# A change to a kernel

A Trainium2 kernel in raw Bass. Each change is traced through the code before it is run; then its result is given, and at the end why.

## The inputs

From the reference program:

~~~python
kernel_name = 'mk_adaln_ffn_d2_seqx_r8_5d3135'
~~~

The reference program's inputs, by name, type and shape:

~~~text
x: float32 [128, 32, 512]
cond_128: float32 [128, 128]
fside_S_0: float32 [32]
L0_cond_W0: float32 [128, 128]
L0_cond_b0: float32 [128]
L0_cond_W1: float32 [128, 128]
L0_cond_b1: float32 [128]
L0_cond_W2: float32 [128, 8]
L0_cond_b2: float32 [8]
L0_cond_weight: float32 [8, 32, 32, 1]
L0_cond_bias_k: float32 [8, 32]
L0_ffn_W_base: float32 [512, 512]
L0_ffn_b_base: float32 [512]
L0_ffn_enc0: float32 [32, 512]
L0_ffn_enc1: float32 [8, 512]
L0_ffn_coefs0: float32 [3, 512, 32]
L0_ffn_coefs1: float32 [3, 512, 8]
L0_ffn_mask0: bool [3, 512, 32]
L0_ffn_mask1: bool [3, 512, 8]
L1_cond_weight: float32 [32, 8, 9]
L1_cond_c_weight: float32 [32, 128]
L1_ffn_w1: float32 [1376, 512]
L1_ffn_w2: float32 [512, 1376]
L1_ffn_w3: float32 [1376, 512]
~~~

## The kernel

This version passes the check below.

~~~python
import concourse.bass as bass
from concourse import mybir
from contextlib import ExitStack
FP32 = mybir.dt.float32
BF16 = mybir.dt.bfloat16
FP32R = mybir.dt.float32r
ALU = mybir.AluOpType
ACT = mybir.ActivationFunctionType
AX = mybir.AxisListType
P = 128
BATCH, CH, H = 128, 32, 512
PH = 4
Q = H // PH
TB = P // CH
TILES = BATCH // TB
KATT = 8
EXPERTS = 3
RANK = 40
GROUPS, TAPS = 4, 9
GC = CH // GROUPS
SLOTS = TAPS + 2 * (PH - 1)
HID = 1376
HK = (HID + P - 1) // P
HL = HID - (HK - 1) * P
CHUNKS = [(0, 464), (464, 464), (928, 448)]
NC = len(CHUNKS)
CW = 464
EGROUPS = [(0, 4), (4, 8), (8, HK)]
COND_OPS = 3 * P + KATT + CH + 2
COND_ROWS = H + CH + KATT
EPS = 1e-5
MAGIC = 12582912.0
U1 = 4
WEFF_BANKS = (2, 3, 6, 4)
STAGE0 = 21
def build(nc, x, cond_ops, cond_rows, expert_ops, wbT, enc, coefs, masks, fT, convw, fw1, fw3, fw2, out):
    ctx = ExitStack()
    with ctx:
        def sb(name, shape, dt):
            return ctx.enter_context(nc.sbuf_tensor(name, shape, dt))
        def sem(name):
            return ctx.enter_context(nc.semaphore(name))
        x1_all = sb("x1_all", [P, TILES, H], FP32)
        zq_all = sb("zq_all", [P, TILES, PH, P], BF16)
        up_q = [sb(f"up_q{n}", [P, PH, HID], BF16) for n in range(2)]
        down_q = sb("down_q", [P, HK, H], BF16)
        step = sb("step", [P, TILES], FP32)
        ident = sb("ident", [P, P], FP32)
        identb = sb("identb", [P, P], BF16)
        wsum = sb("wsum", [P, 3, 2], FP32)
        wtot = sb("wtot", [P, 3, 2], FP32)
        wmean = sb("wmean", [P, 3], FP32)
        whalf = sb("whalf", [P, 2, 3], FP32)
        REGION = 9664
        region = sb("region", [P, REGION], FP32)
        used = [0]
        def cut(n):
            used[0] += n
            assert used[0] <= REGION, used[0]
            return region[:, used[0] - n:used[0]]
        mixw = cut(TILES * P).rearrange("p (t c) -> p t c", t=TILES)
        neg = cut(HID // 2).bitcast(BF16)
        xs = cut(U1 * H).rearrange("p (s r q) -> p s r q", s=U1, r=PH)
        rows6 = cut(TILES * P // 2).bitcast(BF16)
        toep = cut(SLOTS * CH).rearrange("p (s c) -> p s c", s=SLOTS)
        used[0] = 0
        gate = cut(2 * HID).rearrange("p (s n) -> p s n", s=2)
        g = cut(2 * HID).rearrange("p (s n) -> p s n", s=2)
        gmag = cut(HID)
        gq = cut(HID).bitcast(BF16).rearrange("p (s n) -> p s n", s=2)
        hT = cut(HK * P).bitcast(BF16).rearrange("p (s k c) -> p s k c", s=2, k=HK)
        weff = [sb(f"weff{n}", [P, PH, H], FP32R) for n in range(2)]
        yT = [[sb(f"yT{s}_{n}", [P, PH, P], FP32R) for n in range(2)] for s in range(2)]
        x1p = [sb(f"x1p{s}", [P, TB, Q + 2], FP32) for s in range(2)]
        zmax = sb("zmax", [P, P], FP32)
        mraw = sb("mraw", [P, 1], FP32)
        step1 = sb("step1", [P, 1], FP32)
        scale = sb("scale", [P, 2], FP32)
        srep = sb("srep", [P, P], FP32)
        zs = sb("zs", [P, PH, P], FP32)
        ft_sb = x1_all[:, 0:4, :]
        wb_sb = x1_all[:, 4:8, :]
        cf_sb = x1_all[:, 9, 0:EXPERTS * PH * RANK].rearrange("p (e n) -> p e n", e=EXPERTS)
        mcf = x1_all[:, 8, 0:EXPERTS * PH * RANK].rearrange("p (e n) -> p e n", e=EXPERTS)
        cfs = x1_all[:, 10, 0:2 * PH * RANK].rearrange("p (a n) -> p a n", a=2)
        mk_sb = x1_all[:, 15, H // 2:H // 2 + EXPERTS * PH * RANK // 4].bitcast(mybir.dt.uint8).rearrange("p (e n) -> p e n", e=EXPERTS)
        co_sb = x1_all[:, 12, 0:COND_OPS]
        cond_sb, w0_sb, w1c_sb = (co_sb[:, n * P:(n + 1) * P] for n in range(3))
        w2c_sb = co_sb[:, 3 * P:3 * P + KATT]
        cw_sb = co_sb[:, 3 * P + KATT:3 * P + KATT + CH]
        b0_sb = co_sb[:, COND_OPS - 2:COND_OPS - 1]
        b1_sb = co_sb[:, COND_OPS - 1:COND_OPS]
        h1_sb = x1_all[:, 13, 0:128]
        h2_sb = x1_all[:, 13, 128:256]
        nmax = x1_all[:, 13, 298:299]
        esum = x1_all[:, 13, 299:300]
        einv = x1_all[:, 13, 300:301]
        e_sb = x1_all[:, 13, 304:312]
        att = x1_all[:, 13, 312:320]
        ones1 = x1_all[0:1, 13, 384:512]
        cr_sb = x1_all[0:1, 17:19, :].rearrange("p a n -> p (a n)")[:, 0:COND_ROWS]
        bb_sb, fs_sb, b2_sb = cr_sb[:, 0:H], cr_sb[:, H:H + CH], cr_sb[:, H + CH:COND_ROWS]
        enc_sb = x1_all[0:RANK, 14, :]
        g_sb = x1_all[0:RANK, 11, :]
        attT = x1_all[0:KATT, 16, 0:BATCH]
        eo_sb = zq_all[0:KATT, 8:13, :, :].rearrange("p t r c -> p (t r c)").bitcast(FP32)[:, 0:CH * CH + CH]
        kw_sb = eo_sb[:, 0:CH * CH]
        bk_sb = eo_sb[:, CH * CH:CH * CH + CH]
        cbv = x1_all[:, 16, 192:256]
        cbr = x1_all[:, 16, 256:384].rearrange("p (a n) -> p a n", a=2)
        cbs = x1_all[:, 16, 384:480].bitcast(BF16).rearrange("p (k a n) -> p k a n", k=3, a=2)
        bbr = x1_all[0:1, 19:20, :]
        bbs = x1_all[0:1, 20, :].bitcast(BF16)[:, 0:H]
        bbs2 = x1_all[0:1, 20, :].bitcast(BF16)[:, H:2 * H]
        bbs3 = x1_all[0:1, 15, :].bitcast(BF16)
        bb3 = sb("bb3", [P, H], BF16)
        sel = sb("sel", [P, 2, P], BF16)
        stage = x1_all[:, STAGE0:TILES, :].rearrange("p t n -> p (t n)")[:, 0:PH * HID]
        stage2 = x1_all[:, STAGE0:TILES, :].rearrange("p t n -> p (t n)")[:, 0:HK * H]
        ps = ctx.enter_context(nc.psum_tensor("ps", [P, 8, 512], FP32))
        gT = ps[:, 4:7, 0:4 * P // 2].bitcast(BF16)
        ld_cond = sem("ld_cond")
        ld_coef = sem("ld_coef")
        ld_fold = sem("ld_fold")
        ld_wb = sem("ld_wb")
        ld_rows1 = sem("ld_rows1")
        ld_exp = sem("ld_exp")
        ld_conv = sem("ld_conv")
        ld_rows = sem("ld_rows")
        consts = sem("consts")
        zeroed = sem("zeroed")
        dve0 = sem("dve0")
        h1_mm, h1_act, h2_mm, h2_act = sem("h1_mm"), sem("h1_act"), sem("h2_mm"), sem("h2_act")
        ctx_mm, logit_mm, exp_act = sem("ctx_mm"), sem("logit_mm"), sem("exp_act")
        attT_mm, aggb_mm, aggw_mm = sem("attT_mm"), sem("aggb_mm"), sem("aggw_mm")
        nmax_done, att_done, attT_done, cb_done = sem("nmax_done"), sem("att_done"), sem("attT_done"), sem("cb_done")
        bb_done, cfs_done, g_mm, g_ev = sem("bb_done"), sem("cfs_done"), sem("g_mm"), sem("g_ev")
        weff_sum, weff_high = sem("weff_sum"), sem("weff_high")
        weff_mm, weff_ev, mix_ev, ctx_ev = sem("weff_mm"), sem("weff_ev"), sem("mix_ev"), sem("ctx_ev")
        ld_w = sem("ld_w")
        w_abs = sem("w_abs")
        pool0 = sem("pool0")
        w_half = sem("w_half")
        w_sign = sem("w_sign")
        w_above = sem("w_above")
        w_free = sem("w_free")
        x_loaded = [sem(f"x_loaded{s}") for s in range(U1)]
        shuffled = [sem(f"shuffled{s}") for s in range(2)]
        yhigh_done = sem("yhigh_done")
        yT_mm, yT_ev = sem("yT_mm"), sem("yT_ev")
        x1_mm, x1_done = sem("x1_mm"), sem("x1_done")
        z_mm, zmax_done, zmaxT_mm = sem("z_mm"), sem("zmax_done"), sem("zmaxT_mm")
        mixw_zeroed = sem("mixw_zeroed")
        mraw_done, step_done, scale_done = sem("mraw_done"), sem("step_done"), sem("scale_done")
        srep_mm, srep_done, zs_done, zq_done = sem("srep_mm"), sem("srep_done"), sem("zs_done"), sem("zq_done")
        steps_kept = sem("steps_kept")
        gpart_done = sem("gpart_done")
        rowdeq_done = sem("rowdeq_done")
        up_mm, gate_done, g_done = sem("up_mm"), sem("gate_done"), sem("g_done")
        gmax_done, gstep_done, gscale_done, gdeq_done = sem("gmax_done"), sem("gstep_done"), sem("gscale_done"), sem("gdeq_done")
        gmag_done, gq_done, hT_mm, hT_done = sem("gmag_done"), sem("gq_done"), sem("hT_mm"), sem("hT_done")
        down_mm, y_done, stored = sem("down_mm"), sem("y_done"), sem("stored")
        rowdeq = sb("rowdeq", [P, 2, 2], FP32)
        gmax = sb("gmax", [P, NC], FP32)
        gst = sb("gst", [P, 2, 4], FP32)
        def weight_parts(w):
            if w < 2:
                return [(P, stage[:, r * HID:(r + 1) * HID], up_q[w][:, r, :], HID) for r in range(PH)]
            parts = [(P, stage2[:, 2 * c * H:2 * (c + 1) * H],
                      down_q[:, 2 * c:2 * c + 2, :].rearrange("p k n -> p (k n)"), 2 * H)
                     for c in range((HK - 1) // 2)]
            return parts + [(HL, stage2[0:HL, (HK - 1) * H:HK * H], down_q[0:HL, HK - 1, :], H)]
        def mix_copy(copy, oq, j):
            src = ps[CH * oq:CH * oq + CH, 0:2, :].rearrange("p k n -> p (k n)").rearrange(
                "p (g t j) -> p g t j", t=TILES, j=TB)[:, :, :, j]
            dst = mixw[CH * j:CH * j + CH, :, j * CH + oq:(j + 1) * CH:4].rearrange("p t g -> p g t")
            return copy(dst, src)
        block = ctx.enter_context(nc.Block())
        @block.sync
        def _(sp):
            sp.dma_start(co_sb, cond_ops).then_inc(ld_cond, 16)
            sp.dma_start(cr_sb, cond_rows).then_inc(ld_rows1, 16)
            sp.dma_start(eo_sb, expert_ops).then_inc(ld_exp, 16)
            sp.dma_start(cf_sb, coefs).then_inc(ld_coef, 16)
            sp.dma_start(mk_sb, masks).then_inc(ld_coef, 16)
            sp.dma_start(xs[:, 0], x[0]).then_inc(x_loaded[0], 16)
            sp.dma_start(ft_sb, fT).then_inc(ld_fold, 16)
            sp.dma_start(enc_sb, enc).then_inc(ld_fold, 16)
            sp.dma_start(wb_sb, wbT).then_inc(ld_wb, 16)
            for t in range(1, U1):
                sp.dma_start(xs[:, t], x[t]).then_inc(x_loaded[t], 16)
            sp.wait_ge(zeroed, 1)
            for r in range(PH):
                for gr in range(GROUPS):
                    p0 = gr * GC * PH + r
                    sp.dma_start(toep[p0:p0 + (GC - 1) * PH + 1:PH, PH - 1 + r:PH - 1 + r + TAPS, gr * GC:(gr + 1) * GC],
                                 convw[gr]).then_inc(ld_conv, 16)
            sp.wait_ge(bb_done, 1)
            for k, part in enumerate((bbs, bbs2, bbs3[:, 0:H])):
                sp.dma_start(bb3[k:k + 1, :], part).then_inc(ld_rows, 16)
            sp.wait_ge(cb_done, 1)
            for a in range(2):
                for k in range(3):
                    sp.dma_start(rows6[3 * a + k:3 * a + k + 1, :].rearrange("p (b o) -> p b o", b=BATCH),
                                 cbs[:, k, a, :]).then_inc(ld_rows, 16)
            def shuffle(k, u):
                d = 2 + u
                s, tile = d % 2, 4 * k + d
                sp.wait_ge(x1_done, tile + 1)
                for b in range(TB):
                    sp.dma_start(x1p[s][:, b, 1:Q + 1],
                                 x1_all[b * CH:(b + 1) * CH, tile, :]).then_inc(shuffled[s], 16)
                if not (isinstance(k, int) and tile + U1 >= TILES):
                    sp.dma_start(xs[:, d % U1], x[tile + U1]).then_inc(x_loaded[d % U1], 16)
            shuffle(0, -2)
            shuffle(0, -1)
            with sp.Fori(0, 6) as k:
                for u in range(U1):
                    shuffle(k, u)
            for u in range(6):
                shuffle(6, u)
            with sp.Fori(0, TILES) as t:
                sp.wait_ge(y_done, t + 1)
                sp.dma_start(out[t], x1_all[:, t, :]).then_inc(stored, 16)
            sp.wait_ge(stored, 16 * TILES)
        @block.gpsimd
        def _(pool):
            n = [0]
            def link(ins):
                n[0] += 1
                ins.then_inc(pool0, 1)
                pool.wait_ge(pool0, n[0])
            nc.gpsimd.memset(ones1, 1.0)
            link(nc.gpsimd.memset(ident[:], 0.0))
            link(nc.gpsimd.affine_select(out=ident[:], in_=ident[:], compare_op=ALU.not_equal, fill=1.0,
                                         base=0, pattern=[[-1, P]], channel_multiplier=1))
            nc.gpsimd.nop().then_inc(consts, 1)
            nc.gpsimd.memset(bb3[:], 0.0)
            nc.gpsimd.memset(rows6.bitcast(FP32), 0.0)
            nc.gpsimd.memset(toep, 0.0)
            link(nc.gpsimd.memset(sel[:], 0.0))
            nc.gpsimd.memset(sel[0:3, 0, :], 1.0)
            link(nc.gpsimd.memset(sel[0:6, 1, :], 1.0))
            nc.gpsimd.memset(sel[0:3, 1, :], 0.0)
            nc.gpsimd.tensor_copy(identb[:], ident[:])
            nc.gpsimd.memset(x1p[0][:], 0.0)
            nc.gpsimd.memset(x1p[1][:], 0.0)
            link(nc.gpsimd.memset(wsum[:], 0.0))
            nc.gpsimd.nop().then_inc(zeroed, 1)
            above = 0
            for w in range(3):
                pool.wait_ge(w_abs, 2 * (w + 1))
                link(nc.gpsimd.partition_all_reduce(wtot[:, w, :], wsum[:, w, :], P, bass.bass_isa.ReduceOp.add))
                link(nc.gpsimd.tensor_tensor(wmean[:, w:w + 1], wtot[:, w, 0:1], wtot[:, w, 1:2], ALU.add))
                link(nc.gpsimd.tensor_scalar(wmean[:, w:w + 1], wmean[:, w:w + 1], 1.0 / (H * HID), EPS,
                                             ALU.mult, ALU.max))
                link(nc.gpsimd.tensor_scalar(whalf[:, 0, w:w + 1], wmean[:, w:w + 1], 0.5, None, ALU.mult))
                link(nc.gpsimd.tensor_scalar(whalf[:, 1, w:w + 1], wmean[:, w:w + 1], -0.5, None, ALU.mult))
                nc.gpsimd.nop().then_inc(w_half, 1)
                for rows, src, dst, width in weight_parts(w):
                    link(nc.gpsimd.tensor_scalar(neg[0:rows, 0:width], src, whalf[0:rows, 1, w:w + 1], None, ALU.is_lt))
                    above += 1
                    pool.wait_ge(w_above, above)
                    link(nc.gpsimd.tensor_tensor(dst, dst, neg[0:rows, 0:width], ALU.subtract))
                nc.gpsimd.nop().then_inc(w_free, 1)
        @block.scalar
        def _(act):
            def weight_load(w):
                src = (fw1, fw3, fw2)[w]
                if w < 2:
                    for r in range(PH):
                        act.dma_start(stage[:, r * HID:(r + 1) * HID], src[:, r, :]).then_inc(ld_w, 16)
                else:
                    full = (HK - 1) * P
                    act.dma_start(stage2[:, 0:(HK - 1) * H].rearrange("p (k n) -> p k n", n=H),
                                  src[0:full, :].rearrange("(k p) n -> p k n", p=P)).then_inc(ld_w, 16)
                    act.dma_start(stage2[0:HL, (HK - 1) * H:HK * H], src[full:HID, :]).then_inc(ld_w, 16)
            def weight_sum(w):
                if w < 2:
                    act.wait_ge(ld_w, 16 * PH * (w + 1))
                    nc.scalar.activation(up_q[w][:].rearrange("p r n -> p (r n)"), stage, ACT.Abs,
                                         accum_out=wsum[:, w, 0:1]).then_inc(w_abs, 2)
                else:
                    act.wait_ge(ld_w, 16 * (2 * PH + 2))
                    nc.scalar.activation(down_q[:, 0:HK - 1, :].rearrange("p k n -> p (k n)"),
                                         stage2[:, 0:(HK - 1) * H], ACT.Abs, accum_out=wsum[:, 2, 0:1]).then_inc(w_abs, 1)
                    nc.scalar.activation(down_q[0:HL, HK - 1, :], stage2[0:HL, (HK - 1) * H:HK * H], ACT.Abs,
                                         accum_out=wsum[0:HL, 2, 1:2]).then_inc(w_abs, 1)
            def weight_signs(w):
                act.wait_ge(w_half, w + 1)
                for rows, src, dst, width in weight_parts(w):
                    nc.scalar.activation(dst, src, ACT.Sign, bias=whalf[0:rows, 1, w:w + 1]).then_inc(w_sign, 1)
                    signs[0] += 1
                    act.wait_ge(w_sign, signs[0])
                    nc.scalar.activation(dst, dst, ACT.Relu).then_inc(w_above, 1)
            signs = [0]
            act.wait_ge(ld_cond, 16)
            act.wait_ge(h1_mm, 1)
            nc.scalar.activation(h1_sb, ps[:, 6, 0:BATCH], ACT.Gelu, bias=b0_sb).then_inc(h1_act, 1)
            act.wait_ge(h2_mm, 1)
            nc.scalar.activation(h2_sb, ps[:, 6, 128:256], ACT.Gelu, bias=b1_sb).then_inc(h2_act, 1)
            act.wait_ge(nmax_done, 1)
            nc.scalar.activation(e_sb, ps[:, 7, 0:KATT], ACT.Exp, bias=nmax, accum_out=esum).then_inc(exp_act, 1)
            weight_load(0)
            act.wait_ge(mixw_zeroed, 1)
            act.wait_ge(aggw_mm, 1)
            for oq in (2, 3):
                for j in range(TB):
                    mix_copy(nc.scalar.copy, oq, j).then_inc(mix_ev, 1)
            for r in range(PH):
                act.wait_ge(weff_sum, r + 1)
                nc.scalar.copy(weff[0][:, r, :], wb_sb[:, r, :]).then_inc(weff_high, 1)
            act.wait_ge(zeroed, 1)
            weight_sum(0)
            for w in range(3):
                weight_signs(w)
                if w < 2:
                    act.wait_ge(w_free, w + 1)
                    weight_load(w + 1)
                    weight_sum(w + 1)
            def silu(k, u, c):
                t = 2 * k + u
                c0, width = CHUNKS[c]
                bank = 2 * ((NC * u + c) % 2)
                act.wait_ge(up_mm, NC * t + c + 1)
                if c == 0:
                    act.wait_ge(rowdeq_done, t + 1)
                nc.scalar.activation(gate[:, u, c0:c0 + width], ps[:, bank, 0:width], ACT.Silu,
                                     scale=rowdeq[:, u, 0:1]).then_inc(gate_done, 1)
            def evacuate(k, u):
                t = 2 * k + u
                s = u % 2
                for e, (k0, k1) in enumerate(EGROUPS):
                    act.wait_ge(hT_mm, NC * t + e + 1)
                    if e == 0 and not (isinstance(k, int) and t < 2):
                        act.wait_ge(down_mm, t - 1)
                    rows = [(P, k0, k1)] if k1 < HK else [(P, k0, k1 - 1), (HL, k1 - 1, k1)]
                    for p, a, b in rows:
                        ins = nc.scalar.copy(hT[0:p, s, a:b, :].rearrange("p k c -> p (k c)"),
                                             gT[0:p, e, (a - k0) * P:(b - k0) * P])
                    ins.then_inc(hT_done, 1)
            def act_step(k, u, first=False):
                silu(k, u, 0)
                silu(k, u, 1)
                if not first:
                    evacuate(*((k, 0) if u else (k - 1, 1)))
                silu(k, u, 2)
            act_step(0, 0, first=True)
            act_step(0, 1)
            with act.Fori(1, TILES // 2) as k:
                act_step(k, 0)
                act_step(k, 1)
            evacuate(TILES // 2 - 1, 1)
        @block.vector
        def _(dve):
            n = [0]
            def link(ins):
                n[0] += 1
                ins.then_inc(dve0, 1)
                dve.wait_ge(dve0, n[0])
            V = nc.vector
            def evac_y(k, d):
                t = 4 * k + d
                high, low = (yT[d % 2][n][:].rearrange("p r c -> p (r c)") for n in range(2))
                dve.wait_ge(yT_mm, t + 1)
                V.tensor_copy(high, ps[:, d % 2, :]).then_inc(yhigh_done, 1)
                dve.wait_ge(yhigh_done, t + 1)
                V.tensor_tensor(low, ps[:, d % 2, :], high.bitcast(FP32), ALU.subtract).then_inc(yT_ev, 1)
            V.memset(mixw, 0.0).then_inc(mixw_zeroed, 1)
            dve.wait_ge(ld_coef, 32)
            link(V.tensor_tensor(mcf, cf_sb, mk_sb, ALU.mult))
            link(V.tensor_tensor(cfs[:, 1, :], mcf[:, 0, :], mcf[:, 1, :], ALU.add))
            V.tensor_tensor(cfs[:, 0, :], cfs[:, 1, :], mcf[:, 2, :], ALU.add).then_inc(cfs_done, 1)
            dve.wait_ge(logit_mm, 1)
            V.tensor_reduce(nmax, ps[:, 7, 0:KATT], AX.X, ALU.max, negate=True).then_inc(nmax_done, 1)
            dve.wait_ge(exp_act, 1)
            link(V.reciprocal(einv, esum))
            V.tensor_scalar(att, e_sb, einv, None, ALU.mult).then_inc(att_done, 1)
            dve.wait_ge(attT_mm, 1)
            V.tensor_copy(attT, ps[0:KATT, 7, 128:256]).then_inc(attT_done, 1)
            dve.wait_ge(aggb_mm, 1)
            link(V.tensor_copy(cbv, ps[:, 5, 0:2 * CH]))
            v = cbv.rearrange("p (a n) -> p a n", a=2)
            link(V.tensor_copy(cbs[:, 0], v))
            link(V.tensor_tensor(cbr[:, :, 0:CH], v, cbs[:, 0], ALU.subtract))
            link(V.tensor_copy(cbs[:, 1], cbr[:, :, 0:CH]))
            link(V.tensor_tensor(cbr[:, :, CH:2 * CH], cbr[:, :, 0:CH], cbs[:, 1], ALU.subtract))
            V.tensor_copy(cbs[:, 2], cbr[:, :, CH:2 * CH]).then_inc(cb_done, 1)
            dve.wait_ge(mixw_zeroed, 1)
            dve.wait_ge(aggw_mm, 1)
            for oq in (0, 1):
                for j in range(TB):
                    mix_copy(V.tensor_copy, oq, j).then_inc(mix_ev, 1)
            dve.wait_ge(ld_rows1, 16)
            link(V.tensor_copy(bbs, bb_sb))
            link(V.tensor_tensor(bbr[:, 0, :], bb_sb, bbs, ALU.subtract))
            link(V.tensor_copy(bbs2, bbr[:, 0, :]))
            link(V.tensor_tensor(bbr[:, 0, :], bbr[:, 0, :], bbs2, ALU.subtract))
            V.tensor_copy(bbs3[:, 0:H], bbr[:, 0, :]).then_inc(bb_done, 1)
            dve.wait_ge(g_mm, 1)
            V.tensor_copy(g_sb, ps[0:RANK, 4, :]).then_inc(g_ev, 1)
            dve.wait_ge(ld_wb, 16)
            for r in range(PH):
                dve.wait_ge(weff_mm, r + 1)
                V.tensor_tensor(wb_sb[:, r, :], ps[:, WEFF_BANKS[r], :], wb_sb[:, r, :], ALU.add).then_inc(weff_sum, 1)
            evac_y(0, 0)
            for r in range(PH):
                dve.wait_ge(weff_high, r + 1)
                V.tensor_tensor(weff[1][:, r, :], wb_sb[:, r, :], weff[0][:, r, :].bitcast(FP32),
                                ALU.subtract).then_inc(weff_ev, 1)
            dve.wait_ge(ld_rows, 16 * 9)
            def absmax_z(k, d):
                t = 4 * k + d
                dve.wait_ge(z_mm, t + 1)
                V.tensor_reduce(zmax[:].rearrange("p (b c) -> p b c", b=TB),
                                ps[:, 4 + d % 2, :].rearrange("p (b r c) -> p b c r", b=TB, r=PH),
                                AX.X, ALU.max, apply_absolute_value=True).then_inc(zmax_done, 1)
            def row_scale(k, d):
                t = 4 * k + d
                dve.wait_ge(zmaxT_mm, t + 1)
                V.tensor_reduce(mraw[:], ps[:, 6 + d % 2, 0:P], AX.X, ALU.max).then_inc(mraw_done, 1)
                dve.wait_ge(mraw_done, t + 1)
                V.tensor_scalar(step1[:], mraw[:], EPS, 1.0 / 127.0, ALU.max, ALU.mult).then_inc(step_done, 1)
                dve.wait_ge(step_done, t + 1)
                V.reciprocal(scale[:, d % 2:d % 2 + 1], step1[:]).then_inc(scale_done, 1)
                V.tensor_copy(step[:, bass.ds(t, 1)], step1[:]).then_inc(steps_kept, 1)
            def add_residual(k, d):
                t = 4 * k + d
                dve.wait_ge(x1_mm, t + 1)
                V.tensor_tensor(x1_all[:, t, :], ps[:, 2 + d % 2, :],
                                xs[:, d % U1].rearrange("p r q -> p (r q)"), ALU.add).then_inc(x1_done, 1)
            def quantise_z(k, d):
                t = 4 * k + d
                dve.wait_ge(srep_mm, t + 1)
                V.tensor_copy(srep[:], ps[:, 6 + d % 2, 128:256]).then_inc(srep_done, 1)
                dve.wait_ge(srep_done, t + 1)
                V.tensor_tensor(zs[:].rearrange("p r (b c) -> p b r c", b=TB),
                                ps[:, 4 + d % 2, :].rearrange("p (b r c) -> p b r c", b=TB, r=PH),
                                srep[:].rearrange("p (b one c) -> p b one c", b=TB, one=1).to_broadcast([P, TB, PH, CH]),
                                ALU.mult).then_inc(zs_done, 1)
                dve.wait_ge(zs_done, t + 1)
                V.tensor_scalar(zq_all[:, t].rearrange("p r c -> p (r c)"), zs[:].rearrange("p r c -> p (r c)"),
                                MAGIC, MAGIC, ALU.add, ALU.subtract).then_inc(zq_done, 1)
            def dve_step(k, d, b=True, a=True, q=True):
                if q:
                    absmax_z(k, d - 2)
                    row_scale(k, d - 2)
                if b:
                    add_residual(k, d)
                if a:
                    evac_y(k, d + 1)
                if q:
                    quantise_z(k, d - 2)
            dve_step(0, 0, q=False)
            dve_step(0, 1, q=False)
            with dve.Fori(0, 4) as k:
                for u in range(U1):
                    dve_step(k, u + 2)
            dve.wait_ge(w_free, 3)
            with dve.Fori(4, 7) as k:
                for u in range(U1):
                    dve_step(k, u + 2)
            dve_step(7, 2)
            dve_step(7, 3, a=False)
            dve_step(7, 4, b=False, a=False)
            def row_factors(k, u):
                t = 2 * k + u
                V.tensor_scalar(rowdeq[:, u, :], wmean[:, 0:2], step[:, bass.ds(t, 1)], None,
                                ALU.mult).then_inc(rowdeq_done, 1)
            def gated(k, u, c):
                t = 2 * k + u
                c0, width = CHUNKS[c]
                bank = 2 * ((NC * u + c) % 2) + 1
                if c == 0:
                    dve.wait_ge(rowdeq_done, t + 1)
                dve.wait_ge(gate_done, NC * t + c + 1)
                if c == 0 and not (isinstance(k, int) and t < 2):
                    dve.wait_ge(gq_done, t - 1)
                V.scalar_tensor_tensor(g[:, u, c0:c0 + width], ps[:, bank, 0:width], rowdeq[:, u, 1:2],
                                       gate[:, u, c0:c0 + width], ALU.mult, ALU.mult).then_inc(g_done, 1)
                dve.wait_ge(g_done, NC * t + c + 1)
                V.tensor_reduce(gmax[:, c:c + 1], g[:, u, c0:c0 + width], AX.X, ALU.max,
                                apply_absolute_value=True).then_inc(gpart_done, 1)
            def quantise_g(k, u):
                t = 2 * k + u
                dve.wait_ge(gpart_done, NC * (t + 1))
                V.tensor_reduce(gst[:, u, 0:1], gmax[:], AX.X, ALU.max).then_inc(gmax_done, 1)
                dve.wait_ge(gmax_done, t + 1)
                V.tensor_scalar(gst[:, u, 1:2], gst[:, u, 0:1], EPS, 1.0 / 127.0, ALU.max, ALU.mult).then_inc(gstep_done, 1)
                dve.wait_ge(gstep_done, t + 1)
                V.reciprocal(gst[:, u, 2:3], gst[:, u, 1:2]).then_inc(gscale_done, 1)
                dve.wait_ge(gscale_done, t + 1)
                if not (isinstance(k, int) and t < 2):
                    dve.wait_ge(hT_mm, NC * (t - 1))
                V.tensor_scalar(gmag, g[:, u, :], gst[:, u, 2:3], MAGIC, ALU.mult, ALU.add).then_inc(gmag_done, 1)
                dve.wait_ge(gmag_done, t + 1)
                V.tensor_scalar(gq[:, u, :], gmag, MAGIC, None, ALU.subtract).then_inc(gq_done, 1)
                V.tensor_scalar(gst[:, u, 3:4], gst[:, u, 1:2], wmean[:, 2:3], None, ALU.mult).then_inc(gdeq_done, 1)
            def finish(k, u):
                t = 2 * k + u
                dve.wait_ge(down_mm, t + 1)
                dve.wait_ge(gdeq_done, t + 1)
                V.scalar_tensor_tensor(x1_all[:, t, :], ps[:, 7, :], gst[:, u, 3:4], x1_all[:, t, :],
                                       ALU.mult, ALU.add).then_inc(y_done, 1)
            def dve_step2(k, u, first=False, last=False):
                for c in range(NC):
                    gated(k, u, c)
                if not last:
                    row_factors(*((k + 1, 0) if u else (k, 1)))
                quantise_g(k, u)
                if not first:
                    finish(*((k, 0) if u else (k - 1, 1)))
            dve.wait_ge(steps_kept, TILES - 1)
            row_factors(0, 0)
            dve_step(7, 5, b=False, a=False)
            dve.wait_ge(steps_kept, TILES)
            dve_step2(0, 0, first=True)
            dve_step2(0, 1)
            with dve.Fori(1, TILES // 2 - 1) as k:
                dve_step2(k, 0)
                dve_step2(k, 1)
            dve_step2(TILES // 2 - 1, 0)
            dve_step2(TILES // 2 - 1, 1, last=True)
            finish(TILES // 2 - 1, 1)
        @block.tensor
        def _(pe):
            mm = nc.tensor.matmul
            pe.wait_ge(ld_cond, 16)
            mm(ps[:, 6, 0:BATCH], w0_sb, cond_sb, start=True, stop=True).then_inc(h1_mm, 1)
            pe.wait_ge(consts, 1)
            pe.wait_ge(ld_rows1, 16)
            mm(ps[:, 5, CH:2 * CH], cond_sb, cw_sb, start=True, stop=False)
            mm(ps[:, 5, CH:2 * CH], ones1, fs_sb, start=False, stop=True).then_inc(ctx_mm, 1)
            pe.wait_ge(h1_act, 1)
            mm(ps[:, 6, 128:256], w1c_sb, h1_sb, start=True, stop=True).then_inc(h2_mm, 1)
            pe.wait_ge(h2_act, 1)
            mm(ps[:, 7, 0:KATT], h2_sb, w2c_sb, start=True, stop=False)
            mm(ps[:, 7, 0:KATT], ones1, b2_sb, start=False, stop=True).then_inc(logit_mm, 1)
            pe.wait_ge(att_done, 1)
            nc.tensor.transpose(ps[0:KATT, 7, 128:256], att, ident[:]).then_inc(attT_mm, 1)
            pe.wait_ge(attT_done, 1)
            pe.wait_ge(ld_exp, 16)
            mm(ps[:, 5, 0:CH], attT, bk_sb, start=True, stop=True).then_inc(aggb_mm, 1)
            for o4 in range(CH // 4):
                last = mm(ps[:, o4 // 4, (o4 % 4) * BATCH:(o4 % 4 + 1) * BATCH],
                          kw_sb[:, o4 * P:(o4 + 1) * P], attT, start=True, stop=True)
            last.then_inc(aggw_mm, 1)
            pe.wait_ge(cfs_done, 1)
            pe.wait_ge(ld_fold, 32)
            for c in range(PH):
                last = mm(ps[0:RANK, 4, :], cfs[:, 0, c * RANK:(c + 1) * RANK], ft_sb[:, c, :],
                          start=(c == 0), stop=(c == PH - 1))
            last.then_inc(g_mm, 1)
            pe.wait_ge(g_ev, 1)
            for r in range(PH):
                mm(ps[:, WEFF_BANKS[r], :], enc_sb[:, r * Q:(r + 1) * Q], g_sb, start=True, stop=True).then_inc(weff_mm, 1)
            pe.wait_ge(mix_ev, 16)
            pe.wait_ge(ld_rows, 16 * 9)
            def mix(k, d):
                t = 4 * k + d
                o = ps[:, d % 2, :]
                pe.wait_ge(x_loaded[d % U1], 16 * (k + d // U1 + 1))
                if not (isinstance(k, int) and t < 2):
                    pe.wait_ge(yT_ev, t - 1)
                rows = rows6[:, bass.ds(t * P, P)].rearrange("p (one c) -> p one c", one=1).to_broadcast([P, PH, P])
                mm(o, sel[:, 0, :], rows, start=True, stop=False)
                for r in range(PH):
                    last = mm(o[:, r * P:(r + 1) * P], xs[:, d % U1, r, :], mixw[:, t, :],
                              start=False, stop=(r == PH - 1))
                last.then_inc(yT_mm, 1)
            def ffn0(k, d):
                t = 4 * k + d
                o = ps[:, 2 + d % 2, :]
                pe.wait_ge(yT_ev, t + 1)
                if not (isinstance(k, int) and t < 2):
                    pe.wait_ge(x1_done, t - 1)
                mm(o, sel[:, 0, :], bb3[:], start=True, stop=False)
                for r in range(PH):
                    for n, (yn, wn) in enumerate(((0, 0), (0, 1), (1, 0))):
                        last = mm(o, yT[d % 2][yn][:, r, :], weff[wn][:, r, :],
                                  start=False, stop=(r == PH - 1 and n == 2))
                last.then_inc(x1_mm, 1)
            def conv(k, d):
                t = 4 * k + d
                o = ps[:, 4 + d % 2, :]
                pe.wait_ge(shuffled[d % 2], 16 * TB * (2 * k + d // 2 + 1))
                rows = rows6[:, bass.ds(t * P, P)].rearrange("p (b one c) -> p b one c", b=TB, one=1)\
                    .to_broadcast([P, TB, PH, CH])
                mm(o, sel[:, 1, :], rows, start=True, stop=False)
                for b in range(TB):
                    for dq in (-1, 0, 1):
                        s0 = 2 * PH - 1 - PH * dq
                        last = mm(o[:, b * P:(b + 1) * P], x1p[d % 2][:, b, 1 + dq:1 + dq + Q],
                                  toep[:, s0:s0 + PH, :].rearrange("p r c -> p (r c)"),
                                  start=False, stop=(b == TB - 1 and dq == 1))
                last.then_inc(z_mm, 1)
            def transpose_max(k, d):
                t = 4 * k + d
                pe.wait_ge(zmax_done, t + 1)
                nc.tensor.transpose(ps[:, 6 + d % 2, 0:P], zmax[:], ident[:]).then_inc(zmaxT_mm, 1)
            def spread_scale(k, d):
                t = 4 * k + d
                pe.wait_ge(scale_done, t + 1)
                nc.tensor.transpose(ps[:, 6 + d % 2, 128:256], scale[:, d % 2:d % 2 + 1].to_broadcast([P, P]),
                                    ident[:]).then_inc(srep_mm, 1)
            def pe_step(k, d, b=True, a=True, c=True, q=True):
                if b:
                    ffn0(k, d)
                if q:
                    transpose_max(k, d - 2)
                if a:
                    mix(k, d + 1)
                if q:
                    spread_scale(k, d - 2)
                if c:
                    conv(k, d - 1)
            mix(0, 0)
            pe.wait_ge(weff_ev, PH)
            pe_step(0, 0, c=False, q=False)
            pe.wait_ge(ld_conv, 16 * PH * GROUPS)
            pe_step(0, 1, q=False)
            with pe.Fori(0, 7) as k:
                for u in range(U1):
                    pe_step(k, u + 2)
            pe_step(7, 2)
            pe_step(7, 3, a=False)
            pe_step(7, 4, b=False, a=False)
            pe.wait_ge(zq_done, TILES - 1)
            pe.wait_ge(w_free, 3)
            def up(k, u, c):
                t = 2 * k + u
                c0, width = CHUNKS[c]
                bank = 2 * ((NC * u + c) % 2)
                if not (isinstance(k, int) and NC * t + c < 2):
                    pe.wait_ge(g_done, NC * t + c - 1)
                for r in range(PH):
                    for half in range(2):
                        last = mm(ps[:, bank + half, 0:width], zq_all[:, t, r, :],
                                  up_q[half][:, r, c0:c0 + width], start=(r == 0), stop=(r == PH - 1))
                last.then_inc(up_mm, 1)
            def transpose_g(k, u):
                t = 2 * k + u
                pe.wait_ge(gq_done, t + 1)
                for e, (k0, k1) in enumerate(EGROUPS):
                    if not (isinstance(k, int) and t < 1):
                        pe.wait_ge(hT_done, NC * (t - 1) + e + 1)
                    for c in range(k0, k1):
                        w = P if c < HK - 1 else HL
                        last = nc.tensor.transpose(gT[0:w, e, (c - k0) * P:(c - k0 + 1) * P], gq[:, u, c * P:c * P + w], identb[:])
                    last.then_inc(hT_mm, 1)
            def down(k, u):
                t = 2 * k + u
                if not (isinstance(k, int) and t < 1):
                    pe.wait_ge(y_done, t)
                for e, (k0, k1) in enumerate(EGROUPS):
                    pe.wait_ge(hT_done, NC * t + e + 1)
                    for c in range(k0, k1):
                        w = P if c < HK - 1 else HL
                        last = mm(ps[:, 7, :], hT[0:w, u, c, :], down_q[0:w, c, :],
                                  start=(c == 0), stop=(c == HK - 1))
                last.then_inc(down_mm, 1)
            def pe_step2(k, u):
                before = (k, 0) if u else (k - 1, 1)
                up(k, u, 0)
                up(k, u, 1)
                transpose_g(*before)
                up(k, u, 2)
                down(*before)
            up(0, 0, 0)
            transpose_max(7, 3)
            up(0, 0, 1)
            spread_scale(7, 3)
            up(0, 0, 2)
            pe.wait_ge(zq_done, TILES)
            pe_step2(0, 1)
            with pe.Fori(1, TILES // 2) as k:
                pe_step2(k, 0)
                pe_step2(k, 1)
            transpose_g(TILES // 2 - 1, 1)
            down(TILES // 2 - 1, 1)
def fourier():
    import numpy as np
    n = np.arange(H)
    f = np.zeros((H, H))
    f[0] = np.sqrt(H) / H
    for k in range(1, (H - 1) // 2 + 1):
        angle = 2 * np.pi * ((k * n) % H) / H
        f[2 * k - 1] = np.sqrt(H / 2.0) * 2 / H * np.cos(angle)
        f[2 * k] = np.sqrt(H / 2.0) * 2 / H * np.sin(angle)
    f[H - 1] = np.sqrt(H) / H * np.where(n % 2, -1.0, 1.0)
    return (f * 0.5).astype(np.float32)
def kernel(**inputs):
    import numpy as np
    import concourse.bacc as bacc
    from concourse.bass_utils import run_bass_kernel_spmd
    a = {k: np.asarray(v) for k, v in inputs.items()}
    def phase(m):
        return m.reshape(m.shape[:-1] + (Q, PH)).swapaxes(-1, -2).reshape(m.shape)
    def chunked(m):
        return m.reshape(-1, P, m.shape[-1]).transpose(1, 0, 2)
    def per_expert(c0, c1):
        c = np.concatenate([c0, c1], axis=-1)
        return c.reshape(EXPERTS, PH, P, RANK).transpose(2, 0, 1, 3).reshape(P, EXPERTS, PH * RANK)
    arrays = {
        "x": phase(a["x"]).reshape(TILES, P, PH, Q),
        "cond_ops": np.concatenate([a["cond_128"].T, a["L0_cond_W0"], a["L0_cond_W1"], a["L0_cond_W2"],
                                    a["L1_cond_c_weight"].T, a["L0_cond_b0"].reshape(P, 1),
                                    a["L0_cond_b1"].reshape(P, 1)], axis=1),
        "cond_rows": np.concatenate([phase(a["L0_ffn_b_base"]), a["fside_S_0"], a["L0_cond_b2"]]).reshape(1, COND_ROWS),
        "expert_ops": np.concatenate([a["L0_cond_weight"].reshape(KATT, CH * CH), a["L0_cond_bias_k"]], axis=1),
        "wbT": chunked(phase(phase(a["L0_ffn_W_base"]).T)),
        "enc": phase(np.concatenate([a["L0_ffn_enc0"], a["L0_ffn_enc1"]])),
        "coefs": per_expert(a["L0_ffn_coefs0"], a["L0_ffn_coefs1"]),
        "masks": per_expert(a["L0_ffn_mask0"], a["L0_ffn_mask1"]),
        "fT": chunked(phase(fourier())),
        "convw": a["L1_cond_weight"].reshape(GROUPS, GC, GC, TAPS)[..., ::-1].transpose(0, 2, 3, 1),
        "fw1": a["L1_ffn_w1"].T.reshape(Q, PH, HID), "fw3": a["L1_ffn_w3"].T.reshape(Q, PH, HID),
        "fw2": phase(a["L1_ffn_w2"].T),
    }
    nc = bacc.Bacc("TRN2", target_bir_lowering=False, num_devices=1)
    feeds, args = {}, []
    for name, m in arrays.items():
        feeds["in_" + name] = np.ascontiguousarray(m)
        args.append(nc.dram_tensor("in_" + name, m.shape, mybir.dt.from_np(m.dtype), kind="ExternalInput").ap())
    args.append(nc.dram_tensor("out", (TILES, P, H), FP32, kind="ExternalOutput").ap())
    build(nc, *args)
    r = run_bass_kernel_spmd(nc, [feeds], core_ids=[0])
    y = r.results[0]["out"]
    return y.reshape(BATCH, CH, PH, Q).swapaxes(-1, -2).reshape(BATCH, CH, H)
~~~

## The check

Each version is built for the chip and then run in the instruction-level simulator with its race detector on. The run must end, and the outputs must be finite and agree with the reference within bounds. A version can fail by a data race, a semaphore race, a deadlock, NaN or inf, wrong values, a read of memory that it has not written, or a refusal by the build. The simulator fills memory that was never written with NaN and refuses most reads of bytes that still belong to an earlier tile.

## Change 1, to the kernel above

~~~diff
--- before.py
+++ after.py
@@ -32,6 +32,7 @@
 MAGIC = 12582912.0
 U1 = 4
 WEFF_BANKS = (2, 3, 6, 4)
+WPARTS = (HK + 1) // 2
 STAGE0 = 21
 def build(nc, x, cond_ops, cond_rows, expert_ops, wbT, enc, coefs, masks, fT, convw, fw1, fw3, fw2, out):
     ctx = ExitStack()
@@ -47,8 +48,8 @@
         step = sb("step", [P, TILES], FP32)
         ident = sb("ident", [P, P], FP32)
         identb = sb("identb", [P, P], BF16)
-        wsum = sb("wsum", [P, 3, 2], FP32)
-        wtot = sb("wtot", [P, 3, 2], FP32)
+        wsum = sb("wsum", [P, 3, WPARTS], FP32)
+        wtot = sb("wtot", [P, 3, WPARTS], FP32)
         wmean = sb("wmean", [P, 3], FP32)
         whalf = sb("whalf", [P, 2, 3], FP32)
         REGION = 9664
@@ -143,6 +144,7 @@
         w_half = sem("w_half")
         w_sign = sem("w_sign")
         w_above = sem("w_above")
+        w_below = sem("w_below")
         w_free = sem("w_free")
         x_loaded = [sem(f"x_loaded{s}") for s in range(U1)]
         shuffled = [sem(f"shuffled{s}") for s in range(2)]
@@ -190,19 +192,19 @@
             for t in range(1, U1):
                 sp.dma_start(xs[:, t], x[t]).then_inc(x_loaded[t], 16)
             sp.wait_ge(zeroed, 1)
+            sp.wait_ge(cb_done, 1)
+            for a in range(2):
+                for k in range(3):
+                    sp.dma_start(rows6[3 * a + k:3 * a + k + 1, :].rearrange("p (b o) -> p b o", b=BATCH),
+                                 cbs[:, k, a, :]).then_inc(ld_rows, 16)
+            sp.wait_ge(bb_done, 1)
+            for k, part in enumerate((bbs, bbs2, bbs3[:, 0:H])):
+                sp.dma_start(bb3[k:k + 1, :], part).then_inc(ld_rows, 16)
             for r in range(PH):
                 for gr in range(GROUPS):
                     p0 = gr * GC * PH + r
                     sp.dma_start(toep[p0:p0 + (GC - 1) * PH + 1:PH, PH - 1 + r:PH - 1 + r + TAPS, gr * GC:(gr + 1) * GC],
                                  convw[gr]).then_inc(ld_conv, 16)
-            sp.wait_ge(bb_done, 1)
-            for k, part in enumerate((bbs, bbs2, bbs3[:, 0:H])):
-                sp.dma_start(bb3[k:k + 1, :], part).then_inc(ld_rows, 16)
-            sp.wait_ge(cb_done, 1)
-            for a in range(2):
-                for k in range(3):
-                    sp.dma_start(rows6[3 * a + k:3 * a + k + 1, :].rearrange("p (b o) -> p b o", b=BATCH),
-                                 cbs[:, k, a, :]).then_inc(ld_rows, 16)
             def shuffle(k, u):
                 d = 2 + u
                 s, tile = d % 2, 4 * k + d
@@ -247,53 +249,54 @@
             nc.gpsimd.memset(x1p[1][:], 0.0)
             link(nc.gpsimd.memset(wsum[:], 0.0))
             nc.gpsimd.nop().then_inc(zeroed, 1)
-            above = 0
             for w in range(3):
-                pool.wait_ge(w_abs, 2 * (w + 1))
+                parts = weight_parts(w)
+                pool.wait_ge(w_abs, PH * w + len(parts))
                 link(nc.gpsimd.partition_all_reduce(wtot[:, w, :], wsum[:, w, :], P, bass.bass_isa.ReduceOp.add))
-                link(nc.gpsimd.tensor_tensor(wmean[:, w:w + 1], wtot[:, w, 0:1], wtot[:, w, 1:2], ALU.add))
-                link(nc.gpsimd.tensor_scalar(wmean[:, w:w + 1], wmean[:, w:w + 1], 1.0 / (H * HID), EPS,
+                for i in range(1, len(parts)):
+                    link(nc.gpsimd.tensor_tensor(wtot[:, w, 0:1], wtot[:, w, 0:1], wtot[:, w, i:i + 1], ALU.add))
+                link(nc.gpsimd.tensor_scalar(wmean[:, w:w + 1], wtot[:, w, 0:1], 1.0 / (H * HID), EPS,
                                              ALU.mult, ALU.max))
-                link(nc.gpsimd.tensor_scalar(whalf[:, 0, w:w + 1], wmean[:, w:w + 1], 0.5, None, ALU.mult))
-                link(nc.gpsimd.tensor_scalar(whalf[:, 1, w:w + 1], wmean[:, w:w + 1], -0.5, None, ALU.mult))
-                nc.gpsimd.nop().then_inc(w_half, 1)
-                for rows, src, dst, width in weight_parts(w):
-                    link(nc.gpsimd.tensor_scalar(neg[0:rows, 0:width], src, whalf[0:rows, 1, w:w + 1], None, ALU.is_lt))
-                    above += 1
-                    pool.wait_ge(w_above, above)
-                    link(nc.gpsimd.tensor_tensor(dst, dst, neg[0:rows, 0:width], ALU.subtract))
-                nc.gpsimd.nop().then_inc(w_free, 1)
+                nc.gpsimd.tensor_scalar(whalf[:, 1, w:w + 1], wmean[:, w:w + 1], -0.5, None, ALU.mult).then_inc(w_half, 1)
+                for i, (rows, src, dst, width) in enumerate(parts):
+                    pool.wait_ge(w_below, PH * w + i + 1)
+                    nc.gpsimd.tensor_tensor(dst, dst, neg[0:rows, 0:width], ALU.subtract).then_inc(w_free, 1)
         @block.scalar
         def _(act):
-            def weight_load(w):
+            def raw_parts(w):
                 src = (fw1, fw3, fw2)[w]
                 if w < 2:
-                    for r in range(PH):
-                        act.dma_start(stage[:, r * HID:(r + 1) * HID], src[:, r, :]).then_inc(ld_w, 16)
-                else:
-                    full = (HK - 1) * P
-                    act.dma_start(stage2[:, 0:(HK - 1) * H].rearrange("p (k n) -> p k n", n=H),
-                                  src[0:full, :].rearrange("(k p) n -> p k n", p=P)).then_inc(ld_w, 16)
-                    act.dma_start(stage2[0:HL, (HK - 1) * H:HK * H], src[full:HID, :]).then_inc(ld_w, 16)
+                    return [(stage[:, r * HID:(r + 1) * HID], src[:, r, :], r + 1) for r in range(PH)]
+                parts = [(stage2[:, k * H:(k + 2) * H].rearrange("p (k n) -> p k n", n=H),
+                          src[k * P:(k + 2) * P, :].rearrange("(k p) n -> p k n", p=P),
+                          min(PH, -(-(k + 2) * H // HID))) for k in range(0, HK - 1, 2)]
+                return parts + [(stage2[0:HL, (HK - 1) * H:HK * H], src[(HK - 1) * P:HID, :], PH)]
+            def weight_load(w, done):
+                for dst, raw, needs in raw_parts(w):
+                    if needs == done or w == 0:
+                        act.dma_start(dst, raw).then_inc(ld_w, 16)
             def weight_sum(w):
-                if w < 2:
-                    act.wait_ge(ld_w, 16 * PH * (w + 1))
-                    nc.scalar.activation(up_q[w][:].rearrange("p r n -> p (r n)"), stage, ACT.Abs,
-                                         accum_out=wsum[:, w, 0:1]).then_inc(w_abs, 2)
-                else:
-                    act.wait_ge(ld_w, 16 * (2 * PH + 2))
-                    nc.scalar.activation(down_q[:, 0:HK - 1, :].rearrange("p k n -> p (k n)"),
-                                         stage2[:, 0:(HK - 1) * H], ACT.Abs, accum_out=wsum[:, 2, 0:1]).then_inc(w_abs, 1)
-                    nc.scalar.activation(down_q[0:HL, HK - 1, :], stage2[0:HL, (HK - 1) * H:HK * H], ACT.Abs,
-                                         accum_out=wsum[0:HL, 2, 1:2]).then_inc(w_abs, 1)
+                for i, (rows, src, dst, width) in enumerate(weight_parts(w)):
+                    act.wait_ge(ld_w, 16 * (PH * w + i + 1))
+                    nc.scalar.activation(dst, src, ACT.Abs, accum_out=wsum[0:rows, w, i:i + 1]).then_inc(w_abs, 1)
             def weight_signs(w):
                 act.wait_ge(w_half, w + 1)
-                for rows, src, dst, width in weight_parts(w):
+                for i, (rows, src, dst, width) in enumerate(weight_parts(w)):
+                    p = PH * w + i
                     nc.scalar.activation(dst, src, ACT.Sign, bias=whalf[0:rows, 1, w:w + 1]).then_inc(w_sign, 1)
-                    signs[0] += 1
-                    act.wait_ge(w_sign, signs[0])
+                    act.wait_ge(w_sign, 2 * p + 1)
                     nc.scalar.activation(dst, dst, ACT.Relu).then_inc(w_above, 1)
-            signs = [0]
+                    below = neg[0:rows, 0:width]
+                    if p:
+                        act.wait_ge(w_free, p)
+                        if i and w < 2:
+                            weight_load(w + 1, i)
+                    nc.scalar.activation(below, src, ACT.Sign, bias=whalf[0:rows, 1, w:w + 1], scale=-1.0).then_inc(w_sign, 1)
+                    act.wait_ge(w_sign, 2 * p + 2)
+                    nc.scalar.activation(below, below, ACT.Relu).then_inc(w_below, 1)
+                if w < 2:
+                    act.wait_ge(w_free, PH * (w + 1))
+                    weight_load(w + 1, PH)
             act.wait_ge(ld_cond, 16)
             act.wait_ge(h1_mm, 1)
             nc.scalar.activation(h1_sb, ps[:, 6, 0:BATCH], ACT.Gelu, bias=b0_sb).then_inc(h1_act, 1)
@@ -301,7 +304,6 @@
             nc.scalar.activation(h2_sb, ps[:, 6, 128:256], ACT.Gelu, bias=b1_sb).then_inc(h2_act, 1)
             act.wait_ge(nmax_done, 1)
             nc.scalar.activation(e_sb, ps[:, 7, 0:KATT], ACT.Exp, bias=nmax, accum_out=esum).then_inc(exp_act, 1)
-            weight_load(0)
             act.wait_ge(mixw_zeroed, 1)
             act.wait_ge(aggw_mm, 1)
             for oq in (2, 3):
@@ -311,12 +313,11 @@
                 act.wait_ge(weff_sum, r + 1)
                 nc.scalar.copy(weff[0][:, r, :], wb_sb[:, r, :]).then_inc(weff_high, 1)
             act.wait_ge(zeroed, 1)
+            weight_load(0, 0)
             weight_sum(0)
             for w in range(3):
                 weight_signs(w)
                 if w < 2:
-                    act.wait_ge(w_free, w + 1)
-                    weight_load(w + 1)
                     weight_sum(w + 1)
             def silu(k, u, c):
                 t = 2 * k + u
@@ -386,17 +387,17 @@
             link(V.tensor_copy(cbs[:, 1], cbr[:, :, 0:CH]))
             link(V.tensor_tensor(cbr[:, :, CH:2 * CH], cbr[:, :, 0:CH], cbs[:, 1], ALU.subtract))
             V.tensor_copy(cbs[:, 2], cbr[:, :, CH:2 * CH]).then_inc(cb_done, 1)
-            dve.wait_ge(mixw_zeroed, 1)
-            dve.wait_ge(aggw_mm, 1)
-            for oq in (0, 1):
-                for j in range(TB):
-                    mix_copy(V.tensor_copy, oq, j).then_inc(mix_ev, 1)
             dve.wait_ge(ld_rows1, 16)
             link(V.tensor_copy(bbs, bb_sb))
             link(V.tensor_tensor(bbr[:, 0, :], bb_sb, bbs, ALU.subtract))
             link(V.tensor_copy(bbs2, bbr[:, 0, :]))
             link(V.tensor_tensor(bbr[:, 0, :], bbr[:, 0, :], bbs2, ALU.subtract))
             V.tensor_copy(bbs3[:, 0:H], bbr[:, 0, :]).then_inc(bb_done, 1)
+            dve.wait_ge(mixw_zeroed, 1)
+            dve.wait_ge(aggw_mm, 1)
+            for oq in (0, 1):
+                for j in range(TB):
+                    mix_copy(V.tensor_copy, oq, j).then_inc(mix_ev, 1)
             dve.wait_ge(g_mm, 1)
             V.tensor_copy(g_sb, ps[0:RANK, 4, :]).then_inc(g_ev, 1)
             dve.wait_ge(ld_wb, 16)
@@ -456,7 +457,7 @@
             with dve.Fori(0, 4) as k:
                 for u in range(U1):
                     dve_step(k, u + 2)
-            dve.wait_ge(w_free, 3)
+            dve.wait_ge(w_free, 2 * PH + WPARTS)
             with dve.Fori(4, 7) as k:
                 for u in range(U1):
                     dve_step(k, u + 2)
@@ -626,7 +627,7 @@
             pe_step(7, 3, a=False)
             pe_step(7, 4, b=False, a=False)
             pe.wait_ge(zq_done, TILES - 1)
-            pe.wait_ge(w_free, 3)
+            pe.wait_ge(w_free, 2 * PH + WPARTS)
             def up(k, u, c):
                 t = 2 * k + u
                 c0, width = CHUNKS[c]
~~~

### Trace

1. Hunks in order.
- `WPARTS = (HK + 1) // 2`. HK = 1503 // 128 = 11, so WPARTS = 6.
- `wsum`, `wtot` grow to [P, 3, 6].
- New semaphore `w_below`.
- SP: the `rows6`, `bb3` and `toep` DMAs are reordered. Touches `cb_done`, `bb_done`, `ld_rows`, `ld_conv`.
- Pool: new `w_abs` counts, a chained sum in `wtot`, `whalf` row 0 dropped, the `is_lt` and the `w_above` wait dropped, `w_free` per part.
- ACT: `raw_parts`, a piecewise `weight_load`, per-part `weight_sum` with `ld_w` waits, and `neg` computed by Sign/Relu.
- ACT: the first load moves behind `zeroed`.
- DVE: the `bb` split moves ahead of `mix_copy`.
- DVE and PE wait for `w_free` 14.

2. Shapes. For w < 2 `weight_parts` has 4 parts. For w = 2 it has (11-1)//2 = 5 parts plus the 96-row one, so 6. Total is 4 + 4 + 6 = 14, matching `2 * PH + WPARTS`. `accum_out=wsum[0:rows, w, i:i + 1]` reaches column 5, inside 6. Columns 4 and 5 for w < 2, and rows 96..127 of the last part, come from `link(nc.gpsimd.memset(wsum[:], 0.0))`, and ACT waits `zeroed` before `weight_sum(0)`. `wsum` and `wtot` together grow by 96 bytes per partition. Closed.

3. SP order. Can it hang? SP waits `cb_done` and then `bb_done`; DVE produces them in that order. DVE's `ld_rows1` wait needs the second DMA SP issued, and `cb_done` needs PE's `aggb_mm`, fed by loads issued earlier on SP. PE waits `ld_conv` only before `pe_step(0, 1)`. All targets of these DMAs are zeroed before `zeroed`. `ld_rows` still has 9 DMAs and is only waited at 144, the full total. `bbs` (tile 20), `bbr` (19) and `cbs` (16) do not overlap. `mix_copy` still follows `mixw_zeroed` and `aggw_mm`. No cycle.

4. Pool sum. w = 0 waits `w_abs` 4, w = 1 waits 8, w = 2 waits 8 + 6 = 14; ACT adds one per part. The all-reduce writes all six `wtot` columns, then columns 1.. are added into column 0 through `link`, each waited. `wmean` is linked before `whalf[:, 1, w]`, whose own increment is `w_half`. `whalf[:, 0]` has no remaining reader. Closed.

5. Sign counts. With p = 4w + i, the first Sign brings `w_sign` to 2p + 1 and the second to 2p + 2. At p = 0: 1, 2. At p = 5: 11, 12. At p = 13: 27, 28. Both waits match, and only ACT increments. The value `Sign(-src - 0.5*mean)` then Relu is 1 exactly where src < -0.5*mean, the old `is_lt`. Closed.

6. Is `neg` overwritten while Pool reads it? ACT waits `w_free` ≥ p before writing for part p, and Pool's subtract of part p-1 gives the p-th increment. Pool waits `w_below` 4w + i + 1. `dst` needs the first Relu, which carries only the now unwaited `w_above`. ACT is strict FIFO, and the passing `evacuate` likewise signals two copies with the last one, so `w_below` covers it. At w = 2, `neg[0:96, 0:1024]` fits 1376 columns. `g` later overlaps `neg` (4096..4784), but DVE waits `w_free` 14 first. Closed.

7. Does a new load overwrite stage columns still being read? At w = 0, i = 1, after `w_free` ≥ 1, part 0 of w = 1 is loaded into columns 0..1376; both Signs of part 0 precede `w_below` 1 and so `w_free` 1. For w = 2 the `needs` values are ceil(1024/1376) = 1, ceil(2048/1376) = 2, 3, ceil(4096/1376) = 3, 4, and 4 for the tail. At i = 3 the loads reach column 4096, and columns below 4128 are released. The final loads wait `PH * (w + 1)`. Issue order equals part order, 14 DMAs in all. The stage area is tiles 21..31, and DVE reaches only t = 4*3 + 5 = 17 before its `w_free` wait. Closed.

8. The `ld_w` waits. `weight_load(0, 0)` issues all four DMAs back to back because `w == 0`, each `.then_inc(ld_w, 16)`. Then `weight_sum(0)` does `act.wait_ge(ld_w, 16 * (PH * w + i + 1))`: 16 at i = 0, 32, 48, 64. Does `ld_w` ≥ 16 mean that part 0 landed? All four are in flight on one semaphore. The Trainium skill's page "DMA: Bandwidth & Descriptors" says a DMA's 16 arrives piecemeal from up to 16 engines, that completion is not FIFO per issuing engine, and that with two DMAs in flight on one semaphore the wait for DMA k can pass on DMA k+1's increments. Nothing between the four issues waits for an earlier one.

9. Could sharing one ACT queue order them? The same page denies it: one semaphore per in-flight slot, not one per stream. The old code waited `16 * PH * (w + 1)` and `16 * (2 * PH + 2)`, totals covering everything issued. Other multi-DMA semaphores, such as `ld_coef` 32, `ld_fold` 32 and `ld_rows` 144, are also waited only at full totals, and `x` has one semaphore per slot. So the wait at 16 can be met by different increments. ACT's Abs of `stage[:, 0:1376]` is then unordered with the DMA writing it.

10. Later trips. For w = 1, at i = 0 the wait is 80; parts 1, 2 and 3 may be in flight with part 0, since ACT never waits `ld_w` inside `weight_signs`. For w = 2 the waits are 144, 160, ..., 224 with six DMAs outstanding. Only the last wait of each group (64, 128, 224) is a full total. The same fault repeats at each w.

11. Deadlock between ACT and Pool: ACT part p waits for Pool part p-1, and Pool part p waits for ACT part p. The chain advances. Closed.

12. Weighing. Arithmetic, aliasing, counts and the Pool/ACT handshake close. The partial `ld_w` waits are the first and only fault, met at `weight_sum(0)`, i = 0. They show as a semaphore race, with the unordered read of `stage` as its consequence. The remaining doubt is whether the detector treats DMAs of one queue as ordered. The forecast is a semaphore race.

Verdict before the run: it fails with a semaphore race (chance of passing: 12 in 100).

### Result

The version failed with a semaphore race.

~~~text
SemaphoreRace: Activation (I-445) waits for semaphore $135 ld_w >= 16, which can be met by Activation (I-440) (incremented it to 16) and also by Activation (I-443) (incremented it to 64): on hardware the wait may pass after either.
~~~

## Trying a fix

Step 8 found this fault. Activation's wait I-445 for `ld_w` >= 16 is the `weight_sum(0)` wait at i = 0; I-440 and I-443 are likely its first and fourth loads. Steps 9 and 10 hold too, so every part index needs its own semaphore.

~~~diff
--- before.py
+++ after.py
@@ -139,5 +139,5 @@
         weff_sum, weff_high = sem("weff_sum"), sem("weff_high")
         weff_mm, weff_ev, mix_ev, ctx_ev = sem("weff_mm"), sem("weff_ev"), sem("mix_ev"), sem("ctx_ev")
-        ld_w = sem("ld_w")
+        ld_w = [sem(f"ld_w{i}") for i in range(WPARTS)]
         w_abs = sem("w_abs")
         pool0 = sem("pool0")
@@ -273,10 +273,10 @@
                 return parts + [(stage2[0:HL, (HK - 1) * H:HK * H], src[(HK - 1) * P:HID, :], PH)]
             def weight_load(w, done):
-                for dst, raw, needs in raw_parts(w):
+                for i, (dst, raw, needs) in enumerate(raw_parts(w)):
                     if needs == done or w == 0:
-                        act.dma_start(dst, raw).then_inc(ld_w, 16)
+                        act.dma_start(dst, raw).then_inc(ld_w[i], 16)
             def weight_sum(w):
                 for i, (rows, src, dst, width) in enumerate(weight_parts(w)):
-                    act.wait_ge(ld_w, 16 * (PH * w + i + 1))
+                    act.wait_ge(ld_w[i], 16 * (w + 1 if i < PH else 1))
                     nc.scalar.activation(dst, src, ACT.Abs, accum_out=wsum[0:rows, w, i:i + 1]).then_inc(w_abs, 1)
             def weight_signs(w):
~~~

Parts 0 to 3 are loaded three times, giving 16, 32 and 48; parts 4 and 5 only at w = 2, giving 16. Each reload is issued after `weight_sum` has waited for that index's previous load, so no two loads in flight share a semaphore. Five semaphores are added, which fits. The risk left is a second fault hidden in the `neg` handshake or the reordered loads, but their counts close. Chance of passing: 88 in 100.

The patched version passed the check.

The run confirms that one semaphore per part index cures the race; the patched version was not run on a chip. It keeps the per-part overlap that the change set out to give and costs five semaphores. The first try's "every part index needs its own semaphore" is too strong: one wait per w for the total issued by then, 64, 128 or 224, would also do, at the price of that overlap.

## Why change 1 failed

What decides the case is the rule on the Trainium skill's DMA page: a DMA's 16 comes from engines that finish independently, so two DMAs in flight on one semaphore can fill each other's count. Before the change the waits at `16 * PH * (w + 1)` and `16 * (2 * PH + 2)` asked for every load issued by then.

A chip could be harmed: the page reports stale bytes observed on trn2, in one test program, under a wait of this kind. Abs could sum old `stage` bytes into `wsum` and shift the thresholds (not run).

The trace in hindsight. The forecast was right, and steps 8 and 9 decided it. Step 6 is false in "At w = 2, `neg[0:96, 0:1024]`": the 96-row part has width H = 512, and 1024 belongs to the five 128-row parts; both fit 1376. The result settles the doubt in step 12 for this wait: the detector does not take the increments of `ld_w` by I-440 and I-443, two DMAs of one queue, as ordered. The patched version passed with `w_above` still unwaited, so the check bears out step 6's claim that `w_below` covers the first Relu; no run on a chip tested it. No step rested on left-out lines.

To carry over. When one wait for the total of several DMAs on a shared semaphore is split into per-part waits, check whether a later DMA, issued with no wait for the counted ones, may already be in flight at each partial count; if so, the partial count does not prove that the data landed: wait for the total of all DMAs issued by then, or let no two DMAs in flight share a semaphore.
